# A change to a kernel

A Trainium2 kernel in raw Bass. Each change is traced through the code before it is run; then its result is given, and at the end why.

## The inputs

The reference program's inputs, by name, type and shape:

~~~text
L0_attn_x: float32 [8, 1024, 512]
L0_attn_W1: float32 [512, 3072]
L0_attn_b1: float32 [3072]
L0_attn_W2: float32 [1024, 512]
L0_attn_b2: float32 [512]
L0_attn_init_h: float32 [1024]
L0_ffn_gate_w: float32 [512, 32]
L0_ffn_shared_gate_w: float32 [512, 1024]
L0_ffn_shared_up_w: float32 [512, 1024]
L0_ffn_shared_down_w: float32 [1024, 512]
L0_ffn_routed_gate_w: float32 [32, 512, 1024]
L0_ffn_routed_up_w: float32 [32, 512, 1024]
L0_ffn_routed_down_w: float32 [32, 1024, 512]
~~~

## The kernel

This version passes the check below. Parts that the changes do not touch are left out, as marked.

~~~python
from contextlib import ExitStack
import concourse.bass as bass
from concourse import mybir
ALU = mybir.AluOpType
ACT = mybir.ActivationFunctionType
F32 = mybir.dt.float32
F32R = mybir.dt.float32r
BF16 = mybir.dt.bfloat16
I32 = mybir.dt.int32
U32 = mybir.dt.uint32
AX_X = mybir.AxisListType.X
P = 128
CHUNK = 512
TILES = CHUNK // P
# ... lines 15 to 18 left out
class Shapes:
    def __init__(self, x, W1, gate_w, sgw):
        self.B, self.S, self.D = x.shape
        self.T = self.B * self.S
        self.KD = self.D // P
        self.DIN = W1.shape[1] // 3
        self.NB = self.DIN // P
        self.E = gate_w.shape[1]
        self.I = sgw.shape[1]
        self.NI = self.I // P
        self.NCH = self.T // CHUNK
        self.NT = self.T // P
        self.NU = self.T // UNIT + self.E * SIZES[0]
        self.MOST = (self.T - 1) // PIECE
        self.ROWS = self.NU * UNIT // P + 1
class Kit:
    def __init__(self, nc, ctx):
        self.nc, self.ctx, self.sems = nc, ctx, []
        ctx.callback(self.clear)
# ... lines 38 to 41 left out
    def sb(self, name, shape, dt=F32):
        return self.ctx.enter_context(self.nc.sbuf_tensor(name, shape, dt))
    def ps(self, name, shape, dt=F32):
        return self.ctx.enter_context(self.nc.psum_tensor(name, shape, dt))
    def sem(self, name):
        self.sems.append(self.nc.alloc_semaphore(name))
        return self.sems[-1]
def settle(eng, settled):
    eng.sem_inc(settled, 1)
def matmul_pairs(pe, out, w, x, start, stop):
    pe.matmul(out, w[0], x[0], start=start, stop=False)
    pe.matmul(out, w[0], x[1], start=False, stop=False)
    return pe.matmul(out, w[1], x[0], start=False, stop=stop)
def round_hi(act, hi, raw, done):
    act.activation(hi, raw, ACT.Copy).then_inc(done, 1)
def leave_lo(eng, lo, raw, hi, done):
    eng.tensor_tensor(lo, raw, hi, ALU.subtract).then_inc(done, 1)
def at_least(eng, sem, value):
    if not isinstance(value, int) or value > 0:
        eng.wait_ge(sem, value)
# ... lines 62 to 72 stand in the diff
        self.early_w2 = [e[:, 3] for e in early]
    def hi(self, kb):
        return self.w1[0][:, (kb + self.NB - EARLY) % self.NB]
    def lo(self, kb):
        return self.w1[1][:, kb]
# ... lines 78 to 84 stand in the diff
    x_v = x.rearrange("b s d -> (b s) d").rearrange("(c q p) d -> c p q d", q=TILES, p=P)
    xs_v = xs_dram.rearrange("(c q p) d -> c p q d", q=TILES, p=P)
    ss_t = ss_dram.rearrange("(t p) d -> t p d", p=P)
    with ExitStack() as ctx:
        k = Kit(nc, ctx)
        gup = [k.sb(f"gu_{h}", [P, 2, KD, I], F32R) for h in ("hi", "lo")]
        dnp = [k.sb(f"dn_{h}", [P, NI, D], F32R) for h in ("hi", "lo")]
        rt = k.sb("router", [P, KD, 2, E], F32R)
        QC = I // TILES
        y = k.sb("y_sb", [P, 2, D])
        assert 2 * D == KD * QC
        raw = [y[:].rearrange("p q d -> p (q d)"), k.sb("raw_weights", [P, KD * QC])[:]]
        HALF = TILES // 2
        xq = raw[1].rearrange("p (q d) -> p q d", q=HALF)
        order, parts = [], {}
        def part(key, hi_lo, src):
            stage = raw[len(order) % 2][:, 0:src.shape[1] * src.shape[2]]
            parts[key] = (hi_lo, src, stage.rearrange("p (a b) -> p a b", a=src.shape[1]))
            order.append(key)
# ... lines 104 to 114 left out
        x_in = k.sb("x_in", [P, 2, TILES, D])
        xn = k.sb("xn", [P, TILES, D])
# ... lines 117 to 133 left out
        assert len(pieces) <= 4 and N <= TILES * D
# ... lines 135 to 139 left out
        before = k.sb("before", [P, P], BF16)
# ... lines 141 to 155 left out
        psY = [k.ps(f"psY{i}", [P, D]) for i in range(2)]
# ... lines 157 to 159 left out
        def turned(c, q):
            if isinstance(c, int) and c == 0 and q > 0:
                return (psG[0], psG[1], psU[0])[q - 1][:].rearrange("p (k t) -> p k t", k=KD)
            return psT[:]
        def late(c):
            return not (isinstance(c, int) and c < 2)
        def by_quarter(row):
            return row.rearrange("p (k a i) -> p a k i", k=KD, a=KD)
        def turned_quarters(q):
            return xn[:, q].rearrange("p (r k j) -> p k r j", r=KD, k=KD)
        def by_block(cols):
            return cols.rearrange("p k (r j) -> p k r j", r=KD)
        def by_expert(c):
            if isinstance(c, int) and c == 0:
                return onehot[0:2 * E].rearrange("p t e -> p (t e)")[:, N - 2 * CHUNK:N].bitcast(F32)
            return h[0:2 * E, 0]
        def turned_after(c, b):
            after = (2, 3, 5, 6)
            return after.index(b) if b in after else None
        assert KD == TILES and D == KD * P and P == KD * 32
        x0_loaded = [k.sem(f"x0_loaded{q}") for q in range(TILES - 1)]
# ... lines 181 to 187 stand in the diff
        std_done = k.sem("std_done")
        r0_done = k.sem("r0_done")
        newton = k.sem("newton")
        xn_done = k.sem("xn_done")
        xpose_done = k.sem("xpose_done")
        quarters_loaded = [k.sem(f"quarters_loaded{n}") for n in range(2)]
        quarters_turned = k.sem("quarters_turned")
        xhi_done = k.sem("xhi_done")
        xlo_done = k.sem("xlo_done")
        logits_mm = k.sem("logits_mm")
        by_expert_done = k.sem("by_expert_done")
        by_token_done = k.sem("by_token_done")
        logits_done = k.sem("logits_done")
        top_done = k.sem("top_done")
        topi_done = k.sem("topi_done")
        topf_done = k.sem("topf_done")
        onehot_done = k.sem("onehot_done")
        score_done = k.sem("score_done")
# ... lines 206 to 211 left out
        small = k.sem("small_loaded")
# ... lines 213 to 225 left out
        y_copied = k.sem("y_copied")
        early_loaded = [k.sem(f"early_loaded{n}") for n in range(EARLY)]
# ... lines 228 to 230 left out
        def chunks(eng, one):
            for j in range(2):
                one(j, j, 0, True, NCH > 2)
            if NCH > 4:
                with eng.Fori(1, NCH // 2 - 1) as it:
                    for j in range(2):
                        one(it * 2 + j, j, it, True, True)
            it = NCH // 2 - 1
# ... lines 239 to 244 left out
        def weights(c, b, split):
            if isinstance(c, int) and c == 0:
# ... lines 247 to 252 left out
        def _(sp):
# ... lines 254 to 256 left out
            def store_xT(c, j, it):
                sp.wait_ge(xlo_done, (c + 1) * TILES)
                sp.dma_start(xT_dram[c], xT[j][:].bitcast(F32)).then_inc(xT_stored[j], 16)
            def quarters(c, n):
                if n == 0:
                    sp.wait_ge(xn_done, (c + 1) * TILES)
                    sp.wait_ge(w_lo, len(order))
                at_least(sp, quarters_turned, (c - 2) * TILES + n * HALF)
                for a in range(KD):
                    for r in range(KD):
                        dst = xq[a * 32:(a + 1) * 32].rearrange("p q (r n) -> p q r n", r=KD)[:, :, r]
                        sp.dma_start(dst, xn[r * 32:(r + 1) * 32, n * HALF:(n + 1) * HALF, a * P:(a + 1) * P])\
                            .then_inc(quarters_loaded[n], 16)
            def store_xs(c, j, it):
                sp.wait_ge(xs_done, (c + 1) * TILES)
                sp.dma_start(xs_v[c], x_in[:, j]).then_inc(xs_stored, 16)
            def begin_recurrence():
                sp.wait_ge(u_mm, NCH * NI)
                for n in range(EARLY):
# ... lines 276 to 282 stand in the diff
                if more2 and not (isinstance(c, int) and c == 0):
                    load(*nxt2(c, j, it))
                if more and late(c + 1):
                    quarters(c + 1, 1)
                if more:
                    store_xT(*nxt(c, j, it))
                if not more:
                    begin_recurrence()
                for q in range(TILES):
                    if q == TILES // 2 and more:
                        store_xs(*nxt(c, j, it))
                    sp.wait_ge(y_copied, c * TILES + q + 1)
                    sp.dma_start(ss_t[c * TILES + q][:, 0:D], y[:, q % 2]).then_inc(y_stored[q % 2], 16)
            for q in range(TILES):
                sp.dma_start(x_in[:, 0, q], x_v[0][:, q]).then_inc((x0_loaded + x_loaded[0:1])[q], 16)
            for n, key in enumerate(order):
                at_least(sp, w_lo, n - 1)
                sp.dma_start(parts[key][2], parts[key][1]).then_inc(w_loaded[key], 16)
                if n == 1:
                    load(1, 1, 0)
            store_xT(0, 0, 0)
            store_xs(0, 0, 0)
            if NCH > 2:
                load(2, 0, 1)
            sp.wait_ge(sort_const, 4)
            for s0, s1 in ((0, P), (P, z.ROWS)):
                sp.dma_start(tok_dram[s0 * P:s1 * P].rearrange("(s p) a -> s (p a)", p=P),
                             fill[0:s1 - s0]).then_inc(filled, 16)
            sp.dma_start(b1s[:], b1.rearrange("(g p) -> p g", p=P),
                         allow_slow_non_contiguous=True).then_inc(small, 16)
            sp.dma_start(i0[:], init_h.rearrange("(g p) -> p g", p=P),
# ... lines 314 to 324 stand in the diff
                      allow_small_or_imprecise_dtypes=True).then_inc(const_done, 1)
            pool.memset(eps[:], EPS).then_inc(const_done, 1)
            pool.memset(ident[:], 0.0).then_inc(const_done, 1)
            pool.wait_ge(const_done, 3)
            pool.affine_select(out=ident[:], in_=ident[:], compare_op=ALU.not_equal, fill=1.0, base=0,
                               pattern=[[-1, P]], channel_multiplier=1).then_inc(const_done, 1)
            def prep(c, j, it):
                pool.wait_ge(r0_done, c + 1)
                settle(pool, settled)
                pool.tensor_scalar(vr[:], mv[:, j, :, 1], EPS, None, ALU.add).then_inc(newton, 1)
                pool.wait_ge(newton, c * 5 + 1)
                pool.tensor_tensor(vrr[:], vr[:], r0[:], ALU.mult).then_inc(newton, 1)
                pool.wait_ge(newton, c * 5 + 2)
                pool.tensor_tensor(half[:], vrr[:], r0[:], ALU.mult).then_inc(newton, 1)
                pool.wait_ge(newton, c * 5 + 3)
                settle(pool, settled)
                pool.tensor_scalar(vr[:], half[:], -0.5, 1.5, ALU.mult, ALU.add).then_inc(newton, 1)
                pool.wait_ge(newton, c * 5 + 4)
                at_least(pool, xn_done, (c - 1) * TILES)
# ... lines 344 to 365 left out
            pool.iota(token[:], [[P, NT]], base=0, channel_multiplier=1).then_inc(sort_const, 1)
# ... lines 367 to 373 left out
        def _(act):
# ... lines 375 to 404 left out
            def one(c, j, it, more, more2):
                for b in range(NI):
# ... lines 407 to 415 left out
                    if b == 2 and isinstance(c, int) and c == 0:
# ... lines 417 to 420 left out
                for q in range(TILES):
                    act.wait_ge(y_mm, c * TILES + q + 1)
                    at_least(act, y_stored[q % 2], (c * (TILES // 2) + q // 2) * 16)
                    act.activation(y[:, q % 2], psY[q % 2][:], ACT.Copy).then_inc(y_copied, 1)
                    if more and q == 0:
                        scores(*nxt(c, j, it))
                    if not more and q < EARLY:
                        act.wait_ge(early_loaded[q], 16 * (KD + 1))
                        round_hi(act, begin.hi(q), begin.early_w1[q], early_hi)
# ... lines 430 to 440 left out
        def _(dve):
# ... lines 442 to 446 left out
            def stats_of(c, j, it, q):
                if isinstance(c, int) and c == 0:
# ... lines 449 to 526 left out
            def counts(n):
                t0, t1 = pieces[n]
                dve.wait_ge(piece_mm, n + 1)
                dve.tensor_copy(tot[:, :, t0:t1], psY[n % 2][:, 0:(t1 - t0) * E].rearrange("p (t e) -> p e t", e=E))\
                    .then_inc(piece_read, 1)
            def candidates(n):
                t0, t1 = pieces[n]
                dve.wait_ge(piece_mm, len(pieces) + n + 1)
                dve.tensor_tensor(cand[:, t0:t1], psY[n % 2][:, 0:(t1 - t0) * E].rearrange("p (t e) -> p t e", e=E),
                                  base[:, :, t0:t1].rearrange("p e t -> p t e"), ALU.add).then_inc(piece_read, 1)
            def sort(b):
                if b == 0:
                    dve.wait_ge(xs_stored, 16 * NCH)
# ... lines 540 to 546 left out
                elif b == 4:
# ... lines 548 to 552 left out
                    link(dve.tensor_copy(plan[:, FULL], full_i[:]))
                    link(dve.tensor_scalar(plan[:, FULL], plan[:, FULL], 171.0, None, ALU.mult))
                    link(dve.tensor_copy(full_i[:], plan[:, FULL]))
                    link(dve.tensor_single_scalar(full_i[:], full_i[:], 9, ALU.arith_shift_right))
                elif b == 5:
                    link(dve.tensor_copy(plan[:, FULL], full_i[:]))
                    link(dve.scalar_tensor_tensor(count[:], plan[:, FULL], -float(PIECE), count[:], ALU.mult, ALU.add))
                    link(dve.tensor_copy(count_i[:], count[:]))
                    link(dve.tensor_single_scalar(last_i[:], count_i[:], UNIT.bit_length() - 1, ALU.arith_shift_right))
                    link(dve.tensor_copy(plan[:, LAST], last_i[:]))
                    link(dve.tensor_scalar(plan[:, LAST], plan[:, LAST], 1.0, float(SIZES[0]), ALU.add, ALU.max))
                    for size, wanted in zip(SIZES[1:], SIZES):
                        for n in range(wanted + 1, size):
                            link(dve.scalar_tensor_tensor(plan[:, LAST], plan[:, LAST], float(n), plan[:, LAST],
                                                          ALU.is_equal, ALU.add))
                    dve.tensor_scalar(amount[:, 0], plan[:, FULL], 1.0, None, ALU.add)
                    dve.scalar_tensor_tensor(amount[:, 1], plan[:, FULL], float(PIECE // UNIT), plan[:, LAST],
                                             ALU.mult, ALU.add)
                    link(dve.scalar_tensor_tensor(amount[:, 2], plan[:, LAST], float(2 * P // UNIT), plan[:, FULL],
# ... lines 572 to 575 left out
                    link(dve.tensor_tensor(plan[:, 0:3], before_next[:], amount[:], ALU.subtract))
                    link(dve.scalar_tensor_tensor(off[:], plan[:, FIRST_UNIT], float(UNIT), base[:, :, 0],
                                                  ALU.mult, ALU.subtract))
                elif b == 6:
                    link(dve.tensor_tensor(base, base, off[:].rearrange("p (e a) -> p e a", a=1).to_broadcast([P, E, NT]),
# ... lines 581 to 587 left out
            def slots():
                link(dve.tensor_tensor(cand, cand, onehot[:], ALU.mult))
                link(dve.tensor_reduce(slot_f[:], cand, AX_X, ALU.add))
                link(dve.tensor_copy(slot[:], slot_f[:]))
            def one(c, j, it, more, more2):
                for b in range(NI):
# ... lines 594 to 598 left out
                    if b == 2 and isinstance(c, int) and c == 0:
# ... lines 600 to 605 left out
                    if isinstance(c, int) and c == 0:
# ... lines 607 to 610 left out
                    if more2 and b >= NI - TILES and not (isinstance(c, int) and c == 0):
                        stats_of(*nxt2(c, j, it), b - NI + TILES)
                h_lo(c, NI - 1)
                if more2 and isinstance(c, int) and c == 0:
# ... lines 615 to 624 left out
                if not more:
                    slots()
                    for n in range(EARLY):
                        dve.wait_ge(early_hi, n + 1)
                        leave_lo(dve, begin.lo(n), begin.early_w1[n], begin.hi(n), early_lo)
# ... lines 630 to 643 left out
        def _(pe):
            pe.wait_ge(const_done, 4)
            def transposes(c, j, it, q):
                pe.wait_ge(xn_done, c * TILES + q + 1)
                if not (isinstance(c, int) and c == 0):
# ... lines 649 to 669 left out
            def sort(b):
                cols = onehot[:].rearrange("p t e -> p (t e)")
                for w, b0, n0 in ((ones, 0, 0), (before, 5, len(pieces))):
                    here = range(2 * (b - b0), min(2 * (b - b0) + 2, len(pieces))) if b0 <= b < b0 + 2 else ()
                    for n in here:
                        t0, t1 = pieces[n]
                        if n0 + n == 0:
                            pe.wait_ge(sort_const, 5)
                            pe.wait_ge(onehot_done, NT)
                            pe.wait_ge(y_copied, (NCH - 1) * TILES)
                        at_least(pe, piece_read, n0 + n - 1)
                        pe.matmul(psY[n % 2][:, 0:(t1 - t0) * E], w[:], cols[:, t0 * E:t1 * E],
                                  start=True, stop=True).then_inc(piece_mm, 1)
            def one(c, j, it, more, more2):
                first = isinstance(c, int) and c == 0
                for b in range(NI):
                    cols = slice(b * P, (b + 1) * P)
                    for m, bank, done, freed in ((0, psG[b % 2], g_mm, sg_done), (1, psU[b % 2], u_mm, h_done)):
                        if first and b % 2 == 0:
# ... lines 689 to 694 left out
                    if first and b == 0:
                        router(c, j, it)
                    if first and b == 1:
# ... lines 698 to 706 left out
                for q in range(TILES):
                    sl = slice(q * P, (q + 1) * P)
                    at_least(pe, y_copied, c * TILES + q - 1)
                    for kb in range(NI):
                        if q == 0:
                            pe.wait_ge(hlo_done, c * NI + kb + 1)
                            if first and kb % 2 == 0:
                                pe.wait_ge(w_lo, order.index(("down", kb // 2)) + 1)
                        mm = matmul_pairs(pe, psY[q % 2][:], (hT[:, 0, kb, sl], hT[:, 1, kb, sl]),
                                          (dnp[0][:, kb, :], dnp[1][:, kb, :]), kb == 0, kb == NI - 1)
                    mm.then_inc(y_mm, 1)
                    if more and q == 0:
                        turn_logits(*nxt(c, j, it))
            for q in range(TILES):
                transposes(0, 0, 0, q)
            pe.wait_ge(xlo_done, TILES)
            chunks(pe, one)
def recurrence(nc, k, z, place, banks, xT, xT_dram, begin, b1s, i0, ss_dram, slot, token, tok_dram, plan,
               orders, listed, orders_done, lists_done):
    KD, NB, D, B, NCH = z.KD, z.NB, z.D, z.B, z.NCH
    assert z.E == UNIT
    CPS = z.S // CHUNK
    assert CPS == 2 and B >= 2
    UPS = CPS * NB
    SLOTS = UPS - 5
    ss_t = ss_dram.rearrange("(t p) d -> t p d", p=P)
# ... lines 733 to 741 stand in the diff
    i1 = k.sb("init_sigmoid", [P, NB])
    lf, li, gh, df, pa, qb, hs = (place(name, [P, CHUNK], 128 + 2 * n) for n, name in enumerate(
        ("log_f", "log_i", "g_h", "log_ratio", "pa", "qb", "hs")))
    b2all = place("b2all", [P, D], 142)
    hT = place("rhT", [P, 2, CHUNK], 146, F32R)
    y = place("ry", [P, TILES, D], 182)
    numbers = k.sb("numbers", [UNIT, 2])
    last_place = k.sb("last_place", [UNIT, z.E])
    less = k.sb("less", [UNIT, z.E])
    matches = k.sb("matches", [UNIT, 4, z.E])
    by_piece = k.sb("by_piece", [UNIT, 4, UNIT])
    spare = place("raw_spare", [P, TILES, D], 190)
    assert KD * 3 * P <= 3 * D and TILES == 4
    raw1 = [r[:, 0:3].rearrange("p q d -> p (q d)")[:, 0:KD * 3 * P].rearrange("p (k g n) -> p k g n", k=KD, g=3)
            for r in (y, spare)]
    raw2 = [r[:, 3] for r in (y, spare)]
    gate, psY = banks[0:4], banks[4:8]
    rows_set = k.sem("rows_set")
    init_done = k.sem("init_done")
    consts = k.sem("consts")
    f_mm, i_mm, h_mm, out_mm = (k.sem(f"rec_{n}") for n in ("f_mm", "i_mm", "h_mm", "out_mm"))
    sf_done, si_done, sh_done = (k.sem(f"rec_sigmoid_{n}") for n in "fih")
    lnf_done, lni_done = (k.sem(f"rec_ln_{n}") for n in "fi")
    logf_done, logi_done = (k.sem(f"rec_log_sigmoid_{n}") for n in "fi")
    df_done = k.sem("rec_log_ratio")
    a_done, b_done = k.sem("rec_a"), k.sem("rec_b")
    g_done, bg_done = k.sem("rec_g"), k.sem("rec_bg")
    scan_done, state_done = k.sem("rec_scan"), k.sem("rec_state")
    hi_done, lo_done = k.sem("rec_h_hi"), k.sem("rec_h_lo")
# ... lines 771 to 777 stand in the diff
    w1_loaded = [k.sem(f"w1_loaded{j}") for j in range(2)]
    w2_loaded = [k.sem(f"w2_loaded{j}") for j in range(2)]
    w1_hi, w1_lo, w2_hi, w2_lo = (k.sem(n) for n in ("w1_hi", "w1_lo", "w2_hi", "w2_lo"))
    def bias(g, kb):
        return b1s[:, g * NB + kb:g * NB + kb + 1]
    def bank(n, g):
        return gate[(3 * n + g) % 4]
    def sequences(eng, body):
        body(0, 0, True)
        with eng.Fori(1, B) as seq:
            body(seq * UPS, seq, False)
    def sync(sp, after_first, before_last_two, before_last):
        def load_weights(kb):
            j = kb % 2
            if kb >= EARLY + 2:
                sp.wait_ge(w2_lo, kb - 1)
            for kk in range(KD):
                sp.dma_start(raw1[j][:, kk], begin.raw(kb)[:, kk]).then_inc(w1_loaded[j], 16)
            sp.dma_start(raw2[j], begin.w2v[:, kb, :]).then_inc(w2_loaded[j], 16)
        def load(c, j):
            sp.wait_ge(h_mm, (c - 1) * NB)
            sp.dma_start(xT[j][:].bitcast(F32), xT_dram[c - CPS]).then_inc(xT_loaded[j], 16)
        def store(c, place):
# ... lines 801 to 807 stand in the diff
        after_first(sp)
        store(1, (B - 1) * CPS + 1)
        if B > 2:
            with sp.Fori(1, B - 1) as seq:
                c0 = seq * CPS
                load(c0 + 1, 1)
                store(c0, c0 - CPS)
                load(c0 + 2, 0)
                store(c0 + 1, c0 + 1 - CPS)
        c0 = (B - 1) * CPS
        load(c0 + 1, 1)
        before_last_two(sp)
        store(c0, c0 - CPS)
# ... lines 821 to 827 stand in the diff
        pool.memset(by_piece[:], 0.0).then_inc(rows_set, 1)
        def tail(U, kb):
            pool.wait_ge(scan_done, U + 1)
            settle(pool, settled)
            pool.tensor_copy(state[:, kb:kb + 1], hs[:, CHUNK - 1:CHUNK]).then_inc(state_done, 1)
        def body(u0, seq, first):
            for n in range(UPS):
                U, kb = u0 + n, n % NB
                if first and n < SLOTS:
                    for t in range(n * z.NT // SLOTS, (n + 1) * z.NT // SLOTS):
                        pool.indirect_dma_start(
                            out=tok_dram, out_offset=bass.IndirectOffsetOnAxis(ap=slot[:, t:t + 1], axis=0),
                            in_=token[:, t:t + 1], in_offset=None).then_inc(table_written, 16)
                tail(U, kb)
        body(0, 0, True)
        after_first(pool)
        with pool.Fori(1, B) as seq:
            body(seq * UPS, seq, False)
# ... lines 846 to 852 stand in the diff
            act.activation(hT[:, 0, :], hs[:], ACT.Copy).then_inc(hi_done, 1)
        def hi(kb):
            j, n = kb % 2, (kb - EARLY) // 2 + 1
            act.wait_ge(w1_loaded[j], n * 16 * KD)
            if kb > EARLY:
                act.wait_ge(w2_lo, EARLY)
            round_hi(act, begin.hi(kb), raw1[j], w1_hi)
            act.wait_ge(w2_loaded[j], n * 16)
            round_hi(act, w2[0][:, kb, :], raw2[j], w2_hi)
        for kb in range(EARLY):
            round_hi(act, w2[0][:, kb, :], begin.early_w2[kb], w2_hi)
        def body(u0, seq, first):
            act.preload_act_table_set(SIGMOID_SET)
            for n in range(UPS):
                U, kb = u0 + n, n % NB
                act.wait_ge(f_mm, U + 1)
                act.wait_ge(df_done, U)
                act.activation(lf[:], bank(n, 0)[:], ACT.Sigmoid, bias=bias(GF, kb)).then_inc(sf_done, 1)
# ... lines 871 to 876 stand in the diff
                act.wait_ge(si_done, U + 1)
                act.activation(li[:], li[:], ACT.Ln, bias=tiny[:, 0:1]).then_inc(lni_done, 1)
                act.wait_ge(h_mm, U + 1)
                act.wait_ge(bg_done, U)
                act.activation(gh[:], bank(n, 2)[:], ACT.Sigmoid, bias=bias(GH, kb)).then_inc(sh_done, 1)
                act.wait_ge(df_done, U + 1)
                act.wait_ge(scan_done, U)
                act.activation(qb[:], df[:], ACT.Sigmoid).then_inc(b_done, 1)
                act.activation(pa[:], df[:], ACT.Sigmoid, scale=-1.0).then_inc(a_done, 1)
                if first and n + EARLY < NB:
                    hi(n + EARLY)
                if isinstance(seq, int) and seq == B - 1 and n == UPS - 5:
                    in_last(act)
        body(0, 0, True)
        with act.Fori(1, B - 1) as seq:
            body(seq * UPS, seq, False)
        body((B - 1) * UPS, B - 1, False)
        split(B * UPS - 1)
    def vector(dve, after_lists, in_last, after_last):
        dve.tensor_scalar(bh5[:], b1s[:, GH * NB:(GH + 1) * NB], 0.5, None, ALU.add).then_inc(consts, 1)
        dve.wait_ge(init_done, 1)
        dve.scalar_tensor_tensor(start[:], i0[:], 0.5, i1[:], ALU.add, ALU.max).then_inc(consts, 1)
        def scan(U, n):
            kb = n % NB
            dve.wait_ge(b_done, U + 1)
            dve.wait_ge(g_done, U + 1)
            dve.tensor_tensor(qb[:], qb[:], gh[:], ALU.mult).then_inc(bg_done, 1)
            dve.wait_ge(bg_done, U + 1)
            dve.wait_ge(a_done, U + 1)
            dve.wait_ge(state_done, U)
            dve.wait_ge(hi_done, U)
            dve.wait_ge(lo_done, U)
            first = start if n < NB else state
            dve.tensor_tensor_scan(hs[:], pa[:], qb[:], first[:, kb:kb + 1], ALU.mult, ALU.add)\
                .then_inc(scan_done, 1)
        def split(U):
# ... lines 913 to 918 stand in the diff
                else:
                    dve.wait_ge(out_mm, (c + 1) * NB)
                dve.wait_ge(y_stored[q], c * 16)
                dve.tensor_tensor(y[:, q], psY[q][:], b2all[:], ALU.add).then_inc(y_done, 1)
        def lo(kb):
            j = kb % 2
            dve.wait_ge(w1_hi, kb - EARLY + 1)
# ... lines 926 to 934 stand in the diff
        dve.tensor_copy(orders[:], plan[0:1]).then_inc(orders_done, 1)
        steps = [0]
        def listing(ins):
            steps[0] += 1
# ... lines 939 to 945 stand in the diff
            for h in range(2):
                dve.tensor_scalar(matches[:, h, 1:z.E], plan[0:UNIT, FIRST_PIECE, 1:z.E], numbers[:, h:h + 1], None,
                                  ALU.is_le)
                ins = dve.scalar_tensor_tensor(matches[:, 2 + h], last_place[:], numbers[:, h:h + 1], less[:],
                                               ALU.is_equal, ALU.mult)
            listing(ins)
            listing(dve.tensor_reduce(by_piece[:, :, 0], matches[:], AX_X, ALU.add))
            listing(dve.tensor_scalar(by_piece[:, 2:4, 0], by_piece[:, 2:4, 0], -1.0, float(SIZES[-1]),
                                      ALU.mult, ALU.add))
            listing(dve.transpose(matches[:].rearrange("p h e -> p (h e)"), by_piece[:].rearrange("p h e -> p (h e)")))
            for m in range(2):
                dve.tensor_copy(listed[:, m], matches[0:1, 2 * m:2 * m + 2].rearrange("p h e -> p (h e)"))\
                    .then_inc(lists_done, 1)
        def body(u0, seq, first):
            for n in range(UPS):
                U, kb = u0 + n, n % NB
                lag = not (first and n == 0)
                if lag:
                    scan(U - 1, (n - 1) % UPS)
                    split(U - 1)
                    if first and n - 1 + EARLY < NB:
                        lo(n - 1 + EARLY)
# ... lines 968 to 977 left out
                dve.tensor_tensor(df[:], li[:], lf[:], ALU.subtract).then_inc(df_done, 1)
                dve.wait_ge(sh_done, U + 1)
                dve.scalar_tensor_tensor(gh[:], bank(n, 2)[:], bh5[:, kb:kb + 1], gh[:], ALU.add, ALU.max)\
                    .then_inc(g_done, 1)
                if kb == 0 and lag:
                    output(seq * CPS + n // NB - 1)
                if first and n == NB:
                    list_pieces()
                if first and n == UPS - 1:
                    after_lists(dve)
                if isinstance(seq, int) and seq == B - 1 and n == UPS - 4:
                    in_last(dve)
        body(0, 0, True)
        with dve.Fori(1, B - 1) as seq:
            body(seq * UPS, seq, False)
        body((B - 1) * UPS, B - 1, False)
        scan(B * UPS - 1, UPS - 1)
        split(B * UPS - 1)
# ... lines 996 to 1008 stand in the diff
                pe.wait_ge(y_done, c * TILES)
            for q in range(TILES):
                for w in w2:
                    pe.matmul(psY[q][:], hT[:, 0, q * P:(q + 1) * P], w[:, kb, :],
                              start=kb == 0 and w is w2[0], stop=False)
            pe.wait_ge(lo_done, U + 1)
            for q in range(TILES):
                mm = pe.matmul(psY[q][:], hT[:, 1, q * P:(q + 1) * P], w2[0][:, kb, :],
                               start=False, stop=kb == NB - 1)
                if kb == NB - 1 and q < TILES - 1:
                    mm.then_inc(y_mm, 1)
            mm.then_inc(out_mm, 1)
        def gate_mm(n, g, third, j, done):
            kb = n % NB
            for kk in range(KD):
                mm = matmul_pairs(pe, bank(n, g)[:], (begin.hi(kb)[:, kk, third], begin.lo(kb)[:, kk, third]),
                                  (xT[j][:, 0, kk, :], xT[j][:, 1, kk, :]), kk == 0, kk == KD - 1)
            mm.then_inc(done, 1)
        def body(u0, seq, first):
            for n in range(UPS):
                U, kb, j = u0 + n, n % NB, n // NB
                if kb == 0:
                    at_least(pe, xT_loaded[j], seq * 16)
                if first and EARLY <= n < NB:
                    pe.wait_ge(w1_lo, n - EARLY + 1)
                if not (first and n < 2):
# ... lines 1035 to 1040 left out
                if not (first and n == 0):
                    outputs(U - 1, (n - 1) % UPS, seq * CPS + (n - 1) // NB)
        sequences(pe, body)
        before_last(pe)
        outputs(B * UPS - 1, UPS - 1, NCH - 1)
    UNITS = B * UPS
    freed = {"weights": (h_mm, UNITS), "first xT": (h_mm, UNITS - NB), "scan": (scan_done, UNITS),
             "split": (lo_done, UNITS), "state": (state_done, UNITS), "bank 0": (g_done, UNITS - 1), "bank 1": (logf_done, UNITS),
             "bank 2": (logi_done, UNITS), "bank 3": (g_done, UNITS), "table": (table_written, 16 * z.NT), "outputs": (y_done, NCH * TILES)}
    stored = [(y_stored[q], 16 * NCH) for q in range(TILES)]
    return (sync, gpsimd, scalar, vector, tensor), freed, stored
def recurrent_and_routed(nc, z, base, x, xT, xT_dram, begin, b1s, i0, slot, token, plan,
                         rgw, ruw, rdw, xs_dram, ss_dram, tok_dram, orders, listed, ident, out):
    KD, NI, D, E, T, NU = z.KD, z.NI, z.D, z.E, z.T, z.NU
# ... lines 1055 to 1065 left out
    assert NI == 8 and PARTS == 2 * RING and NU % UNIT == 0 and NU <= D
    x_rows = x.rearrange("b s d -> (b s) d")
    out_rows = out.rearrange("b s d -> (b s) d")
    with ExitStack() as ctx:
# ... lines 1070 to 1075 left out
        programs, freed, stored = recurrence(nc, k, z, place, banks, xT, xT_dram, begin, b1s, i0, ss_dram, slot,
                                             token, tok_dram, plan, orders, listed, orders_done, lists_done)
        recurrence_sync, recurrence_gpsimd, recurrence_scalar, recurrence_vector, recurrence_tensor = programs
        whi = [place(f"whi{q}", [P, 4, 512], at, F32R) for q, at in enumerate((0, 24, 32, 40, 48, 56))]
        wlo = [place(f"wlo{q}", [P, 4, 512], at, F32R) for q, at in enumerate((8, 16, 64, 72, 80, 88))]
        first_raw = [place(f"first_raw{q}", [P, 4, 512], at) for q, at in enumerate((8, 16, 64, 72, 80, 88))]
        xT = place("txT", [P, 2, KD, PIECE], 96, F32R)
        raw = [place(f"raw{n}", [P, 4, 512], at) for n, at in enumerate((108, 116, 134))]
        sg = [place(f"tsg{n}", [P, PIECE], 128 + 1.5 * n) for n in range(2)]
        h = [place(f"th{n}", [P, PIECE], 131 + 1.5 * n) for n in range(2)]
        xr = [place(f"xr{g}", [P, D], 142 + 2 * g) for g in range(GROUPS)]
        yo = [place(f"yo{g}", [P, D], 148 + 2 * g) for g in range(GROUPS)]
        hT = place("thT", [P, 2, NI, PIECE], 154, F32R)
        ss = [place(f"shared_and_s{g}", [P, 2 * D], 178 + 4 * g) for g in range(GROUPS)]
        xg = [place(f"xg{g}", [P, D], 190 + 2 * g) for g in range(GROUPS)]
        places = place("places", [P, NU // UNIT, UNIT], 196, I32)
        harmless = place("harmless", [P, D], 196)
# ... lines 1093 to 1099 left out
        psG, psU, psY = banks[1:3], banks[3:5], banks[5:8]
# ... lines 1101 to 1132 left out
        def unit(u):
            return nc.s_assert_within(u, 0, NU, skip_runtime_bounds_check_because="the units of all experts are NU at most")
        def third(eng, n, there, absent):
            if isinstance(n, int):
# ... lines 1137 to 1149 left out
        def experts(eng, piece, own):
            def expert(e, split):
# ... lines 1152 to 1154 left out
                first = isinstance(e, int) and e == 0
                with eng.If(full > 0):
                    if first:
# ... lines 1158 to 1162 left out
                piece(p + full, e, n, split, full if first else None)
# ... lines 1164 to 1174 left out
        def bank_x(p, g):
            return first_turned(g) if isinstance(p, int) and p == 0 else psX
        def raw_of(q, e):
            return first_raw[q][:] if isinstance(e, int) and e == 0 else raw[q % RING][:]
# ... lines 1179 to 1190 left out
        def _(sp):
            def read_table(sp):
                sp.wait_ge(*freed["table"])
                for b in range(STEP):
                    runs = tok_dram[b * UNIT:(b + NU) * UNIT].rearrange("(j i r) a -> i j (r a)", i=UNIT, r=UNIT)
                    sp.dma_start(places[b * UNIT:(b + 1) * UNIT], runs).then_inc(places_loaded, 16)
            def first_part(sp):
                sp.wait_ge(*freed["first xT"])
# ... lines 1199 to 1231 left out
        def _(pool):
            def fetch(dst, src, at, done):
                pool.indirect_dma_start(out=dst, out_offset=None, in_=src,
                                        in_offset=bass.IndirectOffsetOnAxis(ap=at, axis=0)).then_inc(done, 16)
            def index(at, g, rows=P):
                return at[0:rows, g * STEP:g * STEP + 1]
# ... lines 1238 to 1249 left out
            def gathers(p, u, nxt):
# ... lines 1251 to 1259 left out
                for done, count in stored:
# ... lines 1261 to 1280 left out
            def scatters(p, n):
                for g in range(2):
                    scatter(p, g, P)
                if isinstance(n, int):
# ... lines 1285 to 1287 left out
            def landed(p):
# ... lines 1289 to 1292 left out
            def expert(e):
# ... lines 1294 to 1298 left out
                SIZE = MOST_UNITS
                with pool.If(full > 0):
                    with pool.Fori(0, MOST) as i:
                        with pool.If(full > i):
                            at = unit(u + i * SIZE)
                            gathers(p + i, at, unit(u + (i + 1) * SIZE))
                            targets(p + i, at, third + i)
                            scatters(p + i, SIZE)
                            landed(p + i)
                at = unit(u + full * SIZE)
                gathers(p + full, at, unit(u + full * SIZE + n))
                targets(p + full, at, third + full)
                scatters(p + full, n)
                landed(p + full)
# ... lines 1313 to 1330 left out
        def _(act):
# ... lines 1332 to 1342 left out
            def piece(p, e, n, split, full):
# ... lines 1344 to 1367 left out
                first = full is not None
                for b in range(NI):
                    silu(b)
                    if first and b == NI - 2:
                        hi(0)
                    if not first and b >= 2:
# ... lines 1374 to 1378 left out
                    if first and b in (0, 2, 4):
                        own_part(act, own, OWN[b // 2], full)
                if first:
# ... lines 1382 to 1401 left out
        def _(dve):
# ... lines 1403 to 1428 left out
            def piece(p, e, n, split, full):
                first = full is not None
# ... lines 1431 to 1440 left out
                def total(g):
# ... lines 1442 to 1444 left out
                    dve.tensor_tensor(yo[g][:], psY[g][:], ss[g][:, 0:D], ALU.add).then_inc(z_done[g], 1)
                def result(g):
                    dve.wait_ge(zs_done[g], p + 1)
                    dve.tensor_tensor(yo[g][:], yo[g][:], ss[g][:, D:2 * D], ALU.mult).then_inc(zm_done[g], 1)
# ... lines 1449 to 1451 left out
                for b in range(NI):
# ... lines 1453 to 1456 left out
                    if first and b in (0, 2, 4):
                        own_part(dve, own, OWN[b // 2], full)
                    if not first and b >= 2:
                        lo(b // 2 - 1, (b % 2,))
                if first:
# ... lines 1462 to 1488 left out
        def _(pe):
# ... lines 1490 to 1531 left out
            def down(half, g):
                q = D0 + half
                for kb in range(KH):
                    b = half * KH + kb
                    for a, w in ((0, whi), (0, wlo), (1, whi)):
                        mm = pe.matmul(psY[g][:], hT[:, a, b, g * P:(g + 1) * P], w[q][:, kb, :],
# ... lines 1538 to 1562 left out
def moe_recurrent_kernel(nc, x, W1, b1, W2, b2, init_h, gate_w, sgw, suw, sdw, rgw, ruw, rdw, out):
    z = Shapes(x, W1, gate_w, sgw)
    xT_dram = nc.dram_tensor("xT_dram", [z.NCH, P, 2, z.KD, CHUNK], F32).ap()
    xs_dram = nc.dram_tensor("xs_dram", [z.T, z.D], F32).ap()
    ss_dram = nc.dram_tensor("ss_dram", [z.T, 2 * z.D], F32).ap()
    tok_dram = nc.dram_tensor("tok_dram", [z.ROWS * P, 1], I32).ap()
    with ExitStack() as ctx:
        k = Kit(nc, ctx)
        ident = k.sb("ident", [P, P])
        b1s = k.sb("b1s", [P, 3 * z.NB])
        i0 = k.sb("init_h_by_channel", [P, z.NB])
        slot = k.sb("slot", [P, z.NT], I32)
        token = k.sb("token", [P, z.NT], I32)
        plan = k.sb("plan", [P, 5, z.E])
        orders = k.sb("orders", [1, 5, z.E], I32)
        assert z.E + z.MOST + 1 <= 2 * UNIT
        listed = k.sb("listed", [1, 2, 2 * UNIT], I32)
        base = (nc.sbuf_base + 31) // 32 * 32
        xT = [k.sb(f"xT{j}", [P, 2, z.KD, CHUNK], F32R) for j in range(2)]
        assert nc.sbuf_base == base + 32 * 1024
        def at(name, shape, kib, dt=F32):
# ... lines 1584 to 1594 stand in the diff
        "L0_ffn_gate_w", "L0_ffn_shared_gate_w", "L0_ffn_shared_up_w", "L0_ffn_shared_down_w",
        "L0_ffn_routed_gate_w", "L0_ffn_routed_up_w", "L0_ffn_routed_down_w"]
def kernel(**inputs):
    import numpy as np
    import concourse.bacc as bacc
    from concourse.bass_utils import run_bass_kernel_spmd
    nc = bacc.Bacc("TRN2", target_bir_lowering=False, num_devices=1)
    arrays, args = {}, []
    for name in _INS:
        a = np.ascontiguousarray(inputs[name])
        arrays[f"in_{name}"] = a
        args.append(nc.dram_tensor(f"in_{name}", a.shape, mybir.dt.from_np(a.dtype), kind="ExternalInput").ap())
    args.append(nc.dram_tensor("out_0", inputs["L0_attn_x"].shape, F32, kind="ExternalOutput").ap())
    moe_recurrent_kernel(nc, *args)
    r = run_bass_kernel_spmd(nc, [arrays], core_ids=[0])
    return r.results[0]["out_0"]
~~~

## The check

Each version is built for the chip and then run in the instruction-level simulator with its race detector on. The run must end, and the outputs must be finite and agree with the reference within bounds. A version can fail by a data race, a semaphore race, a deadlock, NaN or inf, wrong values, a read of memory that it has not written, or a refusal by the build. The simulator fills memory that was never written with NaN and refuses most reads of bytes that still belong to an earlier tile. The race detector takes semaphore waits and drains, with what follows from them, as order. Queue order serves between TensorE's matmuls and transposes, except in the row-tile case below; on another engine it does not order a compute instruction's write after an earlier compute instruction's read, whatever the distance. It also counts as data races, when nothing orders them, two engines on one PSUM bank and 32-partition quadrant, reads included; two matmuls from different row tiles of one tiling mode into one bank and quadrant; and two Pool instructions in which different Q7 cores both read or both write the same 16 partitions, the cores being counted from each operand's start partition. A wait on an engine's compute instruction covers its earlier compute instructions. Most reads of SBUF or PSUM bytes last written under another tensor's name are refused, padding included.

## Change 1, to the kernel above

~~~diff
--- before.py
+++ after.py
@@ -62,11 +62,11 @@
 EARLY = 3
 FIRST_PIECE, FIRST_UNIT, FIRST_THIRD, FULL, LAST = range(5)
 class Begin:
-    def __init__(self, z, W1, W2, b2, w1, early, b2row):
+    def __init__(self, z, W1, W2, b2, w1, early):
         self.w1v = W1.rearrange("(k p) n -> p k n", p=P).rearrange("p k (g n) -> p k g n", g=3)
         self.w2v = W2.rearrange("(k p) n -> p k n", p=P)
         self.b2 = b2.rearrange("(a n) -> a n", a=1)
-        self.w1, self.b2row = w1, b2row
+        self.w1 = w1
         self.NB = z.NB
         self.early_w1 = [e[:, 0:3].rearrange("p q d -> p (q d)").rearrange("p (k g n) -> p k g n", k=z.KD, g=3)
                          for e in early]
@@ -78,7 +78,7 @@
     def raw(self, kb):
         return self.w1v[:, :, :, kb * P:(kb + 1) * P]
 def shared_sweep(nc, z, x, gate_w, sgw, suw, sdw, xT, xT_dram, xs_dram, ss_dram, onehot, ident, tok_dram,
-                 slot, token, plan, b1, b1s, init_h, i0, begin):
+                 slot, token, plan, b1, b1s, init_h, i0, begin, y_stored):
     NT, T = z.NT, z.T
     N = NT * z.E
     KD, NI, E, D, I, NCH = z.KD, z.NI, z.E, z.D, z.I, z.NCH
@@ -181,7 +181,6 @@
         x_loaded = [k.sem(f"x_loaded{j}") for j in range(2)]
         xs_stored = k.sem("xs_stored")
         xT_stored = [k.sem(f"xT_stored{j}") for j in range(2)]
-        y_stored = [k.sem(f"y_stored{j}") for j in range(2)]
         stats_done = k.sem("stats_done")
         mv_done = k.sem("mv_done")
         std_first = k.sem("std_first")
@@ -276,7 +275,6 @@
                     for kk in range(KD):
                         sp.dma_start(begin.early_w1[n][:, kk], begin.raw(n)[:, kk]).then_inc(early_loaded[n], 16)
                     sp.dma_start(begin.early_w2[n], begin.w2v[:, n, :]).then_inc(early_loaded[n], 16)
-                sp.dma_start(begin.b2row[:], begin.b2).then_inc(small, 16)
             def one(c, j, it, more, more2):
                 if more and late(c + 1):
                     quarters(c + 1, 0)
@@ -314,11 +312,10 @@
                          allow_slow_non_contiguous=True).then_inc(small, 16)
             chunks(sp, one)
             sp.wait_ge(filled, 32)
-            sp.wait_ge(small, 48)
+            sp.wait_ge(small, 32)
             sp.wait_ge(xs_stored, 16 * NCH)
             for j in range(2):
                 sp.wait_ge(xT_stored[j], 16 * (NCH // 2))
-                sp.wait_ge(y_stored[j], 16 * (NCH * TILES // 2))
         @block.gpsimd
         def _(pool):
             pool.iota(iota_e[:], [[1, E]], base=0, channel_multiplier=0,
@@ -733,9 +730,8 @@
     GI, GF, GH = 2, 1, 0
     SIGMOID_SET, TINY = "sigmoid_and_others", 1e-30
     w2 = [place(f"w2_{h}", [P, NB, D], 150 + 16 * n, F32R) for n, h in enumerate(("hi", "lo"))]
-    w1, b2row = begin.w1, begin.b2row
+    w1 = begin.w1
     bh5 = k.sb("bh5", [P, NB])
-    one_row = k.sb("one_row", [1, P])
     tiny = k.sb("tiny", [P, 1])
     start = k.sb("start", [P, NB])
     state = k.sb("state", [P, NB])
@@ -771,7 +767,7 @@
     y_mm, y_done = k.sem("rec_y_mm"), k.sem("rec_y_done")
     xT_loaded = [k.sem(f"rec_xT_loaded{j}") for j in range(2)]
     y_stored = [k.sem(f"rec_y_stored{q}") for q in range(TILES)]
-    b2_mm = k.sem("b2_mm")
+    b2_loaded = k.sem("b2_loaded")
     list_step = k.sem("list_step")
     table_written = k.sem("table_written")
     settled = k.sem("settled2")
@@ -801,7 +797,9 @@
             for q in range(TILES):
                 sp.wait_ge(y_done, c * TILES + q + 1)
                 sp.dma_start(ss_t[place * TILES + q][:, D:2 * D], y[:, q]).then_inc(y_stored[q], 16)
-        for kb in range(EARLY, NB):
+        load_weights(EARLY)
+        sp.dma_start(b2all[:], begin.b2.to_broadcast([P, D])).then_inc(b2_loaded, 16)
+        for kb in range(EARLY + 1, NB):
             load_weights(kb)
         store(0, (B - 1) * CPS)
         load(2, 0)
@@ -821,7 +819,6 @@
         before_last(sp)
         store(c0 + 1, c0 + 1 - CPS)
     def gpsimd(pool, after_first):
-        pool.memset(one_row[:], 1.0).then_inc(rows_set, 1)
         pool.memset(tiny[:], TINY).then_inc(rows_set, 1)
         pool.iota(numbers[:], [[UNIT, 2]], base=0, channel_multiplier=1,
                   allow_small_or_imprecise_dtypes=True).then_inc(rows_set, 1)
@@ -846,7 +843,7 @@
     def scalar(act, in_last):
         act.preload_act_table_set(SIGMOID_SET)
         act.activation(i1[:], i0[:], ACT.Sigmoid).then_inc(init_done, 1)
-        act.wait_ge(rows_set, 2)
+        act.wait_ge(rows_set, 1)
         def split(U):
             act.wait_ge(scan_done, U + 1)
             act.wait_ge(out_mm, U)
@@ -871,6 +868,9 @@
                 if not (first and n == 0):
                     split(U - 1)
                 act.wait_ge(i_mm, U + 1)
+                if first and n == 0:
+                    for landed in begin.landed:
+                        act.wait_ge(*landed)
                 act.activation(li[:], bank(n, 1)[:], ACT.Sigmoid, bias=bias(GI, kb)).then_inc(si_done, 1)
                 act.wait_ge(sf_done, U + 1)
                 act.activation(lf[:], lf[:], ACT.Ln, bias=tiny[:, 0:1]).then_inc(lnf_done, 1)
@@ -913,6 +913,8 @@
             dve.wait_ge(hi_done, U + 1)
             dve.tensor_tensor(hT[:, 1, :], hs[:], hT[:, 0, :], ALU.subtract).then_inc(lo_done, 1)
         def output(c):
+            if isinstance(c, int) and c == 0:
+                dve.wait_ge(b2_loaded, 16)
             for q in range(TILES):
                 if q < TILES - 1:
                     dve.wait_ge(y_mm, c * (TILES - 1) + q + 1)
@@ -926,9 +928,7 @@
             leave_lo(dve, begin.lo(kb), raw1[j], begin.hi(kb), w1_lo)
             dve.wait_ge(w2_hi, kb + 1)
             leave_lo(dve, w2[1][:, kb, :], raw2[j], w2[0][:, kb, :], w2_lo)
-        dve.wait_ge(b2_mm, 1)
-        dve.tensor_copy(b2all[:], psY[0][:]).then_inc(consts, 1)
-        dve.wait_ge(consts, 3)
+        dve.wait_ge(consts, 2)
         for kb in range(EARLY):
             dve.wait_ge(w2_hi, kb + 1)
             leave_lo(dve, w2[1][:, kb, :], begin.early_w2[kb], w2[0][:, kb, :], w2_lo)
@@ -939,7 +939,7 @@
             ins.then_inc(list_step, 1)
             dve.wait_ge(list_step, steps[0])
         def list_pieces():
-            dve.wait_ge(rows_set, 4)
+            dve.wait_ge(rows_set, 3)
             dve.tensor_tensor(last_place[:], plan[0:UNIT, FIRST_PIECE], plan[0:UNIT, FULL], ALU.add)
             dve.memset(matches[:, 0:2, 0:1], 0.0)
             listing(dve.tensor_scalar(less[:], plan[0:UNIT, LAST], -1.0, float(SIZES[-1]), ALU.mult, ALU.add))
@@ -996,13 +996,9 @@
         after_last(dve)
         output(NCH - 1)
     def tensor(pe, before_last):
-        pe.wait_ge(rows_set, 1)
-        pe.matmul(psY[0][:], one_row[:], b2row[:], start=True, stop=True).then_inc(b2_mm, 1)
         def outputs(U, n, c):
             kb = n % NB
             pe.wait_ge(hi_done, U + 1)
-            if isinstance(U, int) and U == 0:
-                pe.wait_ge(consts, 3)
             if isinstance(U, int) and U < NB:
                 pe.wait_ge(w2_lo, U + 1)
             if kb == 0:
@@ -1584,11 +1580,12 @@
             return nc.alloc_sbuf_tensor_at(name, shape, dt, offset=base + kib * 1024)
         w1 = [at(f"w1_{h}", [P, z.NB, z.KD, 3, P], 32 + 48 * n, F32R) for n, h in enumerate(("hi", "lo"))]
         early = [at(f"early_raw{n}", [P, 4, z.D], 38 + 8 * n) for n in range(EARLY)]
-        b2row = at("b2row", [1, z.D], 98)
-        begin = Begin(z, W1, W2, b2, w1, early, b2row)
+        begin = Begin(z, W1, W2, b2, w1, early)
+        y_stored = [k.sem(f"y_stored{j}") for j in range(2)]
+        begin.landed = [(stored, 16 * (z.NCH * TILES // 2)) for stored in y_stored]
         with nc.sbuf_tensor("onehot", [P, z.NT, z.E], BF16) as onehot:
             shared_sweep(nc, z, x, gate_w, sgw, suw, sdw, xT, xT_dram, xs_dram, ss_dram, onehot, ident,
-                         tok_dram, slot, token, plan, b1, b1s, init_h, i0, begin)
+                         tok_dram, slot, token, plan, b1, b1s, init_h, i0, begin, y_stored)
         recurrent_and_routed(nc, z, base, x, xT, xT_dram, begin, b1s, i0, slot, token, plan,
                              rgw, ruw, rdw, xs_dram, ss_dram, tok_dram, orders, listed, ident, out)
 _INS = ["L0_attn_x", "L0_attn_W1", "L0_attn_b1", "L0_attn_W2", "L0_attn_b2", "L0_attn_init_h",
~~~

### Trace

1. Hunks in diff order.
 - `Begin`: `b2row` argument and attribute dropped.
 - `shared_sweep` signature: receives `y_stored`; the local allocation goes.
 - `begin_recurrence`: the `b2row` DMA on `small` goes.
 - End of the sweep's SP stream: `small` 48 becomes 32; the two final `y_stored` waits go.
 - `recurrence` setup: `b2row`, `one_row`, `b2_mm` go; `b2_loaded` comes.
 - SP: `load_weights(EARLY)`, then a broadcast DMA into `b2all`, then the other weights.
 - Pool: the `one_row` memset goes; `rows_set` counts shift.
 - ACT: `rows_set` 2 becomes 1; waits on `begin.landed` before the first write of `li`.
 - DVE: `output(0)` waits on `b2_loaded`; the `psY[0]` copy goes; `consts` 3 becomes 2; `rows_set` 4 becomes 3.
 - PE: the bias matmul, its `rows_set` wait and the `consts` wait go.
 - Top level: `y_stored` belongs to the outer `Kit`; `begin.landed` is built.

2. `small`. Remaining increments are `b1s` (16) and `i0` (16), both on SP: 32. The removed one was the third. The new wait of 32 is met only by both in full.

3. `rows_set`. Pool now increments at `tiny` (1), `numbers` (2), `by_piece` (3). ACT needs only `tiny` as the Ln bias: 1. `list_pieces` needs `numbers` and `by_piece`: 3. PE's old wait guarded only `one_row`, which no printed line now uses. The check says a wait on an engine's compute instruction covers its earlier compute instructions, so 3 covers all.

4. `consts`. Increments are `bh5` (1) and `start` (2), the second after `init_done`. The DVE wait of 2 matches. PE's `consts` wait held the first `outputs` write to `psY[0]` behind the DVE read of the bias. That matmul and that read are both gone, so the hazard left with its guard. PE's first `outputs` still waits `hi_done` 1 and `w2_lo` 1, and starts its group with `start=kb == 0 and w is w2[0]`.

5. Is the broadcast DMA legal? `begin.b2` is DRAM `[1, D]`; `to_broadcast([P, D])` gives step 0 in the leading dimension with count 128. The destination `b2all[:]` is SBUF, F32, 128 partitions of 2 KiB. No dtype cast is seen, as the old `b2row` was also the F32 default. The Trainium skill's DMA page allows a source to repeat elements; only a destination may not. It also confines small leading dims to few engines, but both sides here are 128. Legal.

6. Who else touches 142 to 144 KiB when that DMA starts? In the sweep these bytes can belong to buffers such as `x_in`. The sweep's SP still waits `xs_stored`, both `xT_stored`, `filled` and `small` before its block ends; loads into `x_in` precede their consumers. The only DMAs no longer awaited are reads of `y_sb`. Whether `y_sb` reaches 142 is settled in step 8.

7. Is `b2all` read too early? The calls are `if kb == 0 and lag: output(seq * CPS + n // NB - 1)`. In `body(0, 0, True)`, n=0 has `lag` false; n=8 gives c = 0+1-1 = 0, an int, so DVE waits `b2_loaded` 16 before its first read. The next call comes at n=0 of the next body with c=1, then c=2 at n=8; both follow on DVE. The last is `output(NCH - 1)`. One DMA, one full wait of 16: no foreign increment can meet it. The DMA depends on nothing in the recurrence, so no cycle arises; `load_weights(3)` ahead of it has kb < EARLY+2 and waits for nothing.

8. Where does `y_sb` lie? It may still be read by store DMAs when the recurrence begins. NI = 8 gives I = 1024; KD = 4, D = 512. Relative to `base`: the xT pair ends at 32 KiB; then `onehot`, NT·E·2 bytes. `N <= TILES * D` bounds N by 2048, and the slice `N - 2 * CHUNK:N` needs N of at least 1024, so `onehot` is 2 to 4 KiB. `gu` is 2 × 32 KiB, `dn` 2 × 16 KiB, `router` 4·2·E·4 = 32E bytes (1 KiB at E = 32). Thus `y_sb` starts at 32+2+64+32+1 = 131 KiB at least, or 133 with N = 2048, and is 4 KiB long: inside 131 to 137. Even a router of 0.5 KiB keeps the start above 130. This assumes explicit-address tensors do not move the allocator, which the unchanged pairing of `onehot` with the 32 KiB assertion suggests.

9. Which recurrence tensors cover 130 to 137? `lf` is 128-130, `li` 130-132, `gh` 132-134, `df` 134-136, `pa` 136-138, `qb` 138-140, `hs` 140-142, `b2all` 142-144. So step 6 closes: the DMA destination is clear of `y_sb`.

10. Is every first write of 130 to 137 behind the landed waits? ACT writes `lf` first (below `y_sb`), then runs `for landed in begin.landed: act.wait_ge(*landed)`, then writes `li`. ACT's `gh` follows on the same queue. DVE's `df` subtracts `li` and `lf`; its exact waits are in the omitted lines, but it consumes ACT's Ln result of `li`, made after the landed waits. `qb` and `pa` are written by ACT after `df_done`. DVE's earlier work writes `bh5`, `start` and `w2[1]` at 166 and up. SP writes 182 to 198. Small `k.sb` tensors likely do not lie in 128 to 142, where they would clash with the simultaneously live places that cover it fully.

11. Is the landed count complete? Each parity stores 2 tiles per chunk, giving 16·NCH·2, equal to `16 * (NCH * TILES // 2)`. ACT's reuse gate on `y_stored[q % 2]` keeps one store per parity in flight, so a shared count is not filled by a later DMA, the hazard the Trainium skill's DMA page describes. All stores were issued in the sweep: no deadlock.

12. `ss_dram[:, 0:D]` must be landed before the routed gathers. Those wait for `stored`, the recurrence stores of columns D:2D, each after `y_done`. `y_done` 1 comes from DVE after `scan`, which waited `b_done` from ACT after the landed waits. The order follows transitively.

13. Clearing of `y_stored`. Could the sweep's `clear` reset it while stores are in flight? It belongs to the outer `Kit`'s list, not the sweep's, so the sweep's list excludes it. The body of `clear` is left out. The outer clear runs after the later block, in which ACT has waited both full counts. The recurrence's own semaphores use distinct names, `rec_y_stored`.

14. `b2row` at 98 lay inside `w1_lo` for kb = 3 (80+18). With it gone, `lo(3)` has one fewer earlier user. Dropping `one_row` only lowers later small tensors and frees space.

15. Weighing. Every changed constant equals the remaining increments through the last one it needs. The riskiest new access is the first write of `li` and its neighbours while stores out of `y_sb` may be running; `act.wait_ge(*landed)` stands directly before it, and the one earlier write, `lf`, ends at 130 KiB, below `y_sb`. Residual doubt lies in the omitted `clear` body and allocator details. The forecast is that the version passes.

Verdict before the run: it passes the check (chance of passing: 88 in 100).

### Result

The version passed the check.

## Why change 1 passed

A near version failed with a data race:

~~~text
RaceCondition: Single-core race (core 0)
WRITE(log_ratio_4313) without proper synchronization with prior op READ(y_sb) that updates y_stored0 to 512, but this WRITE only waited on y_stored0 >= 496. The prior op is SDMA packets on HWDGE queue of SP (qSPDynamicHW) engines 0,1,2,3,4,5,6,7,8,9,10,11,12,13,14,15 (#593 on engine 0).
Prior Instruction I-428 :  SP DMACopy wait:S[y_copied]>=63 out=[dt.float32@ss_dram_set+8126464:[[1024, 128], [1, 512]]] in=[dt.float32@y_sb_set:[[1024, 128], [1, 512]]] queue=qSPDynamicHW mode=Copy oob_is_err=True cce_op=AluOpType.bypass single_packet=False ant_dge_precooked=True  update:S[y_stored0]+=16
[cut]
~~~

From that version to this one:

~~~diff
--- before.py
+++ after.py
@@ -869,4 +869,7 @@
                     split(U - 1)
                 act.wait_ge(i_mm, U + 1)
+                if first and n == 0:
+                    for landed in begin.landed:
+                        act.wait_ge(*landed)
                 act.activation(li[:], bank(n, 1)[:], ACT.Sigmoid, bias=bias(GI, kb)).then_inc(si_done, 1)
                 act.wait_ge(sf_done, U + 1)
@@ -876,7 +879,4 @@
                 act.wait_ge(h_mm, U + 1)
                 act.wait_ge(bg_done, U)
-                if first and n == 0:
-                    for landed in begin.landed:
-                        act.wait_ge(*landed)
                 act.activation(gh[:], bank(n, 2)[:], ACT.Sigmoid, bias=bias(GH, kb)).then_inc(sh_done, 1)
                 act.wait_ge(df_done, U + 1)
~~~

The riskiest part is the removal of `sp.wait_ge(y_stored[j], 16 * (NCH * TILES // 2))` from the end of the sweep. The last stores may then still be reading `y_sb` while the recurrence reuses its bytes. In this version `act.wait_ge(*landed)` stands before the activation that writes `li`.

In the near version the two waits stood only before the activation that writes `gh`. DVE's `df` subtracts `lf` from `li` and does not depend on `gh`, so it could run first. The message names this pair: the write of `log_ratio_4313`, which had waited for only 496, against the read of `y_sb` that brings `y_stored0` to 512. Offset 8126464 is 62 tiles of 131072 elements. That is the last even tile of 64, so NCH is 16 and the full count is 512.

With N = 2048, `y_sb` likely lies at 133 to 137 KiB. `lf` (128-130) and `li` (130-132) are then below it. `gh`, `df` and `pa` overlap it. `df` consumes the logs that ACT makes after the new wait, and `pa` follows `act.wait_ge(df_done, U + 1)`. DVE's own wait for those logs is in left-out lines.

The deciding rule is the check's: only semaphore waits, drains and what follows from them order the accesses.

On a chip. No chip run of this version is shown, and a pass in the simulator leaves that open.

The trace in hindsight. Steps 8 to 11 decided it: the overlap, the order through `li`, and the full count, which the message confirms as 512. One phrase is false. Step 10 says "SP writes 182 to 198", but in the recurrence SP also writes `b2all` at 142 to 144 and reloads `xT` in the 32 KiB above `base`. Both lie outside `y_sb`, so the conclusion stands. The same step's list of DVE's earlier writes leaves out `orders`, which DVE copies from `plan` before its first `body`; it is allocated before `base`, also clear of `y_sb`.

Step 8's start of 131 or 133 rested on an allocator assumption; the race on `log_ratio` supports an overlap with 134 to 136. Step 10's use of DVE's waits before `df` and step 13's view of `clear` rested on left-out lines. The pass settles both for the simulator only.

To carry over. When a wait for outgoing DMAs is moved past the reuse of their source buffer, map the buffer's bytes onto the new tensors and check that every engine's first overlapping write depends on the moved wait, not only the write that stands next to it.
